# A change to a kernel

A Trainium2 kernel in raw Bass. Each change is traced through the code before it is run; then its result is given, and at the end why.

## The inputs

The reference program's inputs, by name, type and shape:

~~~text
x: float32 [16, 128, 256]
ctx_2048: float32 [16, 128, 256]
mask_BxSxS2_ff0: float32 [16, 128, 128]
g_xattn: float32 [4]
g_ffn: float32 [4]
L0_xattn_Wq: float32 [512, 256]
L0_xattn_Wk: float32 [256, 64]
L0_xattn_Wv: float32 [256, 64]
L0_xattn_Wsk: float32 [256, 64]
L0_xattn_Wsv: float32 [256, 64]
L0_xattn_Wo: float32 [256, 256]
L0_ffn_router_w: float32 [8, 256]
L0_ffn_w1: float32 [8, 256, 128]
L0_ffn_w2: float32 [8, 256, 128]
L0_ffn_w3: float32 [8, 128, 256]
L1_xattn_gamma: float32 []
L1_ffn_gate_w: float32 [8, 256]
L1_ffn_expert_w: float32 [8, 256, 256]
L1_ffn_expert_b: float32 [8, 256]
L2_xattn_wq: float32 [256, 256]
L2_xattn_bq: float32 [256]
L2_xattn_wk: float32 [256, 256]
L2_xattn_bk: float32 [256]
L2_xattn_wv: float32 [256, 256]
L2_xattn_bv: float32 [256]
L2_xattn_wo: float32 [256, 256]
L2_xattn_bo: float32 [256]
L2_ffn_factors: float32 [8, 256, 256]
L2_ffn_bias: float32 [256]
L3_ffn_w12: float32 [8, 256, 256]
L3_ffn_w3: float32 [8, 256, 128]
L3_ffn_router_w: float32 [8, 256]
L3_ffn_expert_bias: float32 [8]
L3_ffn_sw1: float32 [1024, 256]
L3_ffn_sw2: float32 [1024, 256]
L3_ffn_sw3: float32 [256, 1024]
~~~

## The kernel

This version passes the check below. Parts that the changes do not touch are left out, as marked.

~~~python
import numpy as np
from contextlib import ExitStack
import concourse.bass as bass
from concourse import mybir
F32 = mybir.dt.float32
BF16 = mybir.dt.bfloat16
F32R = mybir.dt.float32r
U32 = mybir.dt.uint32
ALU = mybir.AluOpType
ACT = mybir.ActivationFunctionType
AX = mybir.AxisListType
NB = 16
T = 128
C = 256
NC = C // 128
# ... lines 16 to 19 left out
NQB = T // QB
# ... lines 21 to 23 left out
KEYS_T = [64, 64, 128, 128]
KEYS_Q = [(0, 32), (0, 64), (0, 96), (32, 96)]
FILLS_Q = [(0, 0, 4), (1, 0, 4), (2, 0, 2), (2, 2, 2), (3, 0, 2), (3, 2, 2)]
FILLS_T = [(0, 2), (1, 2), (2, 0), (2, 1), (3, 0), (3, 1)]
TOP_E = 8
class Flag:
    def __init__(self, sem, per, credit=0, base=0):
        self.sem, self.per, self.credit = sem, per, base + credit
        self.given = credit
    def at(self, item, k):
        return item * self.per + (k + self.credit)
def bass_program(nc, a, out, n_stages=8):
    ctx = ExitStack()
    with ctx:
        def sb(name, shape, dt=F32):
            return ctx.enter_context(nc.sbuf_tensor(name, shape, dt))
        def sem(name):
            return ctx.enter_context(nc.semaphore(name))
        def flag(name, per, credit=0):
            return Flag(sem(name), per, credit)
        psum = ctx.enter_context(nc.psum_tensor("psum", [128, 8 * 512], F32))
        def bank(n, k=1):
            return psum[:, 512 * n:512 * (n + k)]
        x = sb("x", [128, NB, C])
# ... lines 48 to 54 stand in the diff
        stats = sb("stats", [128, 4, 6])
        mv = sb("mv", [128, 4, 2])
        veps = sb("veps", [128, 4, 1])
# ... lines 58 to 60 left out
        xnT = sb("xnT", [128, 2, NC, 2 * T])
        zero_ready = sem("zero_ready")
        waited = sem("waited")
        w_attn = sb("w_attn", [128, 2560])
        w0x = w_attn[:, 0:768].rearrange("p (c n) -> p c n", c=NC)
        w0c = w_attn[:, 768:1536].rearrange("p (c n) -> p c n", c=NC)
        w0o = w_attn[0:64, 1536:2560].rearrange("p (g n) -> p g n", g=G0)
        ext0 = sb("ext0", [128, HK0 * sum(2 * k for k in KEYS_T)], BF16)
        mxq0 = sb("mxq0", [128, 128], BF16)
        ohq0 = sb("ohq0", [128, 128], BF16)
        ctxT = sb("ctxT", [128, 2, NC, T])
# ... lines 72 to 81 left out
        PT = sb("PT", [128, 12 * 512])
        rden = sb("rden", [128, 512])
        bc_sb = sb("bc_sb", [128, 512])
        sel0 = sb("sel0", [128, 64])
# ... lines 86 to 89 left out
        v0 = arena[:, 10240:14080].rearrange("p (s c w) -> p s c w", s=2, c=3)
        w1a = arena[:, 0:4096].rearrange("p (e c v m) -> p e c v m", e=TOP_E, c=NC, v=2)
        w1b = arena[:, 4096:6144].rearrange("p (e n) -> p e n", e=TOP_E)
        w3e = arena[:, 6144:10240].rearrange("p (c n) -> p c n", c=NC)
        w7a = arena[:, 0:8192].rearrange("p (e c v m) -> p e c v m", e=16, c=NC, v=2)
        w7b = arena[:, 8192:12288].rearrange("p (e n) -> p e n", e=16)
        wr = sb("wr", [128, 3, NC, TOP_E])
        iota8 = sb("iota8", [128, TOP_E])
        ebias = sb("ebias", [96, TOP_E * C], BF16)
        ones96 = sb("ones96", [96, 128], BF16)
        sbias = sb("sbias", [128, TOP_E])
        staging = PT[:, 0:4096]
        half = sb("half", [128, 2, 9])
        lg = sb("lg", [128, 2, TOP_E])
        sg8 = sb("sg8", [128, 2, TOP_E])
        sel8 = sb("sel8", [128, 2, TOP_E])
# ... lines 106 to 109 left out
        th = sb("th", [128, 2, 8])
# ... lines 111 to 124 left out
        sel2s = sb("sel2s", [68, 128])
        v2_ready = sem("v2_ready")
        sel2 = sb("sel2", [96, 8, 128], BF16)
# ... lines 128 to 138 left out
        bkc = sb("bkc", [128, 4])
        rows4 = sb("rows4", [128, 5, C])
        qwT = sb("qwT", [128, 2, NC, C], BF16)
        qw = sb("qw", [128, 2, 2, C], BF16)
        wsc = sb("wsc", [128, 4, 2, 2])
        diag = staging[:, 1024:1536].rearrange("p (n m) -> p n m", n=4)
        onesf = sb("onesf", [128, 128])
        qsc = sb("qsc", [128, 2, 4])
        qt_f = sb("qt_f", [128, C])
# ... lines 148 to 154 left out
        v4_ready = sem("v4_ready")
# ... lines 156 to 161 left out
        fsum = kv_f[:].rearrange("p s c k -> p (s c k)").rearrange("p (c n) -> p c n", c=NC)
        fb = sb("fb", [128, C])
        gs5 = sb("gs5", [128, 1])
        qo = sb("qo", [128, C], BF16)
        qoT = sb("qoT", [128, NC, T], BF16)
        with nc.sbuf_tensor("q_parts", [128, 2, H0, R0], BF16) as q_parts:
# ... lines 168 to 176 stand in the diff
        w_loaded = [sem(f"w_loaded{k}") for k in range(8)]
        prep_w = Flag(sem("prep_w"), 0)
        f = {}
        shared = {}
        def stage_flags(s, names, n_items=NB):
            for n, per, credit in names:
                count = NB // 2 if n[-1] in "01" else NB if (n, per, credit) in LN else n_items
# ... lines 184 to 189 left out
        def give(eng, keys):
            for key in keys:
                fl = f.get(key)
                if fl and fl.given and (key[1], fl.given) not in given:
                    given.add((key[1], fl.given))
                    eng.sem_inc(fl.sem, fl.given)
# ... lines 196 to 226 left out
        ends[0] = (x_done.sem, NB)
        for s in (1, 3, 5, 7):
            fl = f[s, "acc"]
            ends[s] = (fl.sem, fl.at(NB // 2, 0))
        for n, s in enumerate((2, 4, 6)):
            ends[s] = (x_done.sem, NB * (n + 2))
        block = ctx.enter_context(nc.Block())
        def items(eng, front, back, n=NB, unroll=2):
# ... lines 235 to 237 left out
                    back(i * unroll + u, u % 2, lambda v=u: front(i * unroll + (v + 1), (v + 1) % 2, i + (v + 1) // 2))
            for b in range(n - unroll, n):
                nxt = (lambda v=b: front(v + 1, (v + 1) % 2, (v + 1) // 2)) if b + 1 < n else (lambda: None)
# ... lines 241 to 252 stand in the diff
                    load(i * 2 + (u + 2), u)
        def ln_stats(s, dve, b, slot, i4):
            F = lambda n: f[s, n]
# ... lines 256 to 259 left out
        def ln_apply(s, dve, b, i4, out_):
            F = lambda n: f[s, n]
            dve.wait_ge(F("rstd").sem, F("rstd").at(b, 1))
            nc.vector.tensor_scalar(out_, x[:, b], mv[:, i4, 0:1], rstd[:, i4], ALU.subtract, ALU.mult).then_inc(F("xn").sem, 1)
        def rstd_step(st, pool):
            F = lambda n: f[st, n]
            def rs(b, s):
                pool.wait_ge(F("mv").sem, F("mv").at(b, 1))
                plain(pool)
                nc.gpsimd.tensor_scalar(veps[:, s], mv[:, s, 1:2], EPS_LN, None, ALU.add).then_inc(F("veps").sem, 1)
# ... lines 270 to 278 left out
        def split3(V, eng, src, dst, res, fl, item, k0=0):
            if V is nc.gpsimd:
                plain(eng)
            V.tensor_copy(dst(0), src).then_inc(fl.sem, 1)
            eng.wait_ge(fl.sem, fl.at(item, k0 + 1))
            V.tensor_tensor(res, src, dst(0), ALU.subtract).then_inc(fl.sem, 1)
            eng.wait_ge(fl.sem, fl.at(item, k0 + 2))
            if V is nc.gpsimd:
                plain(eng)
            V.tensor_copy(dst(1), res).then_inc(fl.sem, 1)
            eng.wait_ge(fl.sem, fl.at(item, k0 + 3))
            V.tensor_tensor(dst(2), res, dst(1), ALU.subtract).then_inc(fl.sem, 1)
# ... lines 291 to 301 left out
        def s0_dve(dve):
# ... lines 303 to 306 left out
            def split(b, s):
                P = F("parts")
# ... lines 309 to 312 left out
                V.tensor_copy(qp(0, 3), qv.unsqueeze(2).to_broadcast([128, H0, 3, D0])).then_inc(P.sem, 1)
# ... lines 314 to 316 left out
                V.tensor_copy(kp(0), kf).then_inc(P.sem, 1)
                V.tensor_copy(kp(1), kf)
                V.tensor_copy(kp(5), kf)
                dve.wait_ge(P.sem, P.at(b, 1))
                V.tensor_tensor(rv, qv, qp(0, 1).rearrange("p h o d -> p h (o d)"), ALU.subtract).then_inc(P.sem, 1)
                dve.wait_ge(P.sem, P.at(b, 2))
                V.tensor_tensor(kr, kf, kp(0), ALU.subtract).then_inc(P.sem, 1)
                dve.wait_ge(P.sem, P.at(b, 3))
                V.tensor_copy(qp(1, 2), rv.unsqueeze(2).to_broadcast([128, H0, 2, D0])).then_inc(P.sem, 1)
                dve.wait_ge(P.sem, P.at(b, 4))
                V.tensor_copy(kp(2), kr)
                V.tensor_copy(kp(3), kr).then_inc(P.sem, 1)
                dve.wait_ge(P.sem, P.at(b, 5))
                V.tensor_tensor(qp(5, 1).rearrange("p h o d -> p h (o d)"), rv, qp(1, 1).rearrange("p h o d -> p h (o d)"), ALU.subtract)
                dve.wait_ge(P.sem, P.at(b, 6))
                V.tensor_tensor(kp(4), kr, kp(3), ALU.subtract).then_inc(P.sem, 1)
# ... lines 333 to 336 left out
                V.tensor_copy(vv[:, 0:2], kvv).then_inc(P.sem, 1)
            def finish(p):
                wait("pv", p, 1)
                V.reciprocal(rden[64:72], bank(3)[64:72]).then_inc(F("rden").sem, 1)
# ... lines 341 to 343 left out
                V.tensor_tensor(oT0[:].rearrange("p g (b q) -> p b g q", b=NQB), bank(3)[0:64].rearrange("p (b g q) -> p b g q", b=NQB, g=G0),
                                bc_sb[0:64].rearrange("p (b g q) -> p b g q", b=NQB, g=G0), ALU.mult).then_inc(F("oT").sem, 1)
            def update(p):
                wait("y", p, 1)
                V.scalar_tensor_tensor(x[:, p], bank(2)[:, 0:C], gates[:, 0:1], x[:, p], ALU.mult, ALU.add).then_inc(x_done.sem, 1)
            def first():
# ... lines 350 to 355 stand in the diff
                for k, (qb, j, m) in enumerate(FILLS_Q):
                    w = 2 * KEYS_Q[qb][1]
                    wait("sq", b, k + 1)
                    src = bank(4 + 2 * (k % 2), 2).rearrange("p (e c) -> p e c", e=2)[:, :, 0:m * w].rearrange("p e (j w) -> p e j w", w=w)
                    V.tensor_reduce(mx0[:, qb, j:j + m].rearrange("p j e -> p e j"), src, axis=AX.X, op=ALU.max, negate=True).then_inc(F("mx").sem, 1)
                wait("mx", b, 6)
                split3(V, dve, mx0[:].rearrange("p q j e -> p (q j e)"), lambda r: mxp0[:, r], mxr0[:], F("mparts"), b)
# ... lines 363 to 365 left out
                V.tensor_copy(mxq0[0:96, :], bank(2).bitcast(BF16)[0:96, 0:128]).then_inc(F("mxT").sem, 1)
# ... lines 367 to 375 left out
        def s0_act(act):
# ... lines 377 to 380 left out
            def copy_xnT(b, s):
                wait("xnT_psum", b, 1)
                A.copy(xnT[:, s, :, 0:T], bank(0)[:, 0:C].rearrange("p (c t) -> p c t", c=NC)).then_inc(F("xnT").sem, 1)
# ... lines 384 to 390 left out
            def body(p, b, n, s, turn, turn_b):
                wait("kT_psum", b, 1)
                A.copy(kT0[:], bank(1).bitcast(BF16).rearrange("p (j c t) -> p j c t", j=4, c=2)).then_inc(F("qkT").sem, 1)
                for k in range(2):
                    wait("qT_psum", b, k + 1)
                    src = bank(1 + (k + 1) % 2).bitcast(BF16).rearrange("p (j g b q) -> p j b g q", j=2, g=G0, b=NQB)
                    A.copy(qT0[:, 2 * k], src[:, 0])
                    A.copy(qT0[:, 2 * k + 1], src[:, 1]).then_inc(F("qkT").sem, 1)
# ... lines 399 to 407 left out
        def s0_pe(pe):
# ... lines 409 to 454 left out
            def body(p, b, n, s, turn, turn_b):
                if p is not None:
                    values(p, 1 - s, (0, 1))
                P = F("parts")
# ... lines 459 to 477 left out
                for k, (qb, j0, m) in enumerate(FILLS_Q):
                    k0, w = KEYS_Q[qb]
# ... lines 480 to 500 left out
                nc.tensor.transpose(bank(2).bitcast(BF16)[0:96, 0:128], mxp0[:].rearrange("p a r -> p (a r)"), identb[:]).then_inc(F("mxT_psum").sem, 1)
# ... lines 502 to 520 left out
                    t.then_inc(F("st").sem, 1)
# ... lines 522 to 535 left out
                output(p)
            pipeline(pe, first, body, last)
# ... lines 538 to 543 stand in the diff
            for u in range(2):
                ln_apply(st, dve, 2 * p + u, 2 * s + u, xn[:, s, u])
        def ff_front_pe(st, pe, p, s):
            F = lambda n: f[st, n]
            pe.wait_ge(F("xn").sem, F("xn").at(2 * p + 1, 1))
            for c in range(NC):
# ... lines 550 to 552 left out
        def ff_front_act(st, act, p, s):
            F = lambda n: f[st, n]
            act.wait_ge(F("xnT_psum").sem, F("xnT_psum").at(p, 1))
            nc.scalar.copy(xnT[:, s], bank(0).rearrange("p (c t) -> p c t", c=NC)).then_inc(F("xnT").sem, 1)
# ... lines 557 to 567 left out
        def router_dve(st, dve, p):
# ... lines 569 to 576 left out
            def settle(back=0):
                dve.wait_ge(R.sem, R.at(p, k[0] - back))
            dve.wait_ge(F("lg_psum").sem, F("lg_psum").at(p, 1))
            V.tensor_copy(lg[:], bank(1)[:, 0:16].rearrange("p (u e) -> p u e", u=2)).then_inc(F("lg").sem, 1)
            src = lg
            dve.wait_ge(F("lg").sem, F("lg").at(p, 1))
            if st == 7:
# ... lines 584 to 588 left out
                src = sel8
# ... lines 590 to 633 left out
        def glu_pe(st, pe):
            F = lambda n: f[st, n]
            MM = nc.tensor.matmul
            wa, wb, n = (w1a, w1b, 8) if st == 1 else (w7a, w7b, 16)
            def front(p, s, turn):
                ff_front_pe(st, pe, p, s)
            def back(p, s, nxt):
                router_pe(st, pe, p, s)
                for j in range(n + 1):
                    if j < n:
                        pe.wait_ge(F("h").sem, F("h").at(p, j - 1))
                        for v in range(2):
                            for c in range(NC):
                                t = MM(bank(2 + j % 2)[:, 256 * v:256 * (v + 1)], wa[:, j, c, v], xnT[:, s, c], start=(c == 0), stop=(c == NC - 1))
                        t.then_inc(F("up").sem, 1)
                    if j == n // 2:
                        nxt()
                    if j > 0:
                        i = j - 1
                        pe.wait_ge(F("h").sem, F("h").at(p, i + 1))
                        if i < 8:
                            pe.wait_ge(F("acc").sem, F("acc").at(p, i - 1 if (st == 1 or i >= 2) else -1))
                        elif i == 8:
                            pe.wait_ge(F("acc").sem, F("acc").at(p, 0))
                        for u in range(2):
                            o = bank(4 + i % 2 if i < 8 else 6)[:, C * u:C * (u + 1)]
                            if i < 8:
                                t = MM(o, hT[:, i % 2, T * u:T * (u + 1)], wb[:, i], start=True, stop=True)
                            else:
                                t = MM(o, hT[:, i % 2, T * u:T * (u + 1)], wb[:, i], start=(i == 8 and u == 0), stop=(i == n - 1), skip_group_check=True)
                        t.then_inc(F("y").sem, 1)
            items(pe, front, back, n=NB // 2)
# ... lines 666 to 680 left out
        def glu_dve(st, dve):
# ... lines 682 to 686 left out
            def back(p, s, nxt):
# ... lines 688 to 693 left out
                for j in range(n + 1):
                    if j < n:
                        dve.wait_ge(F("silu").sem, F("silu").at(p, j + 1))
                        dve.wait_ge(F("y").sem, F("y").at(p, j - 1))
                        V.tensor_tensor(hT[:, j % 2], sil[:, j % 2], bank(2 + j % 2)[:, 256:512], ALU.mult).then_inc(F("h").sem, 1)
                    if 0 < j <= 8:
                        i = j - 1
                        dve.wait_ge(F("y").sem, F("y").at(p, i + 1))
                        if i > 0:
                            dve.wait_ge(acc.sem, acc.at(p, i))
# ... lines 704 to 709 stand in the diff
                    V.scalar_tensor_tensor(x[:, bass.ds(2 * p, 2)], bank(6).rearrange("p (u c) -> p u c", u=2), gates[:, 7:8], x[:, bass.ds(2 * p, 2)],
                                           ALU.mult, ALU.add).then_inc(acc.sem, 1)
            items(dve, front, back, n=NB // 2)
        def s3_pe(pe):
            F = lambda n: f[3, n]
            MM = nc.tensor.matmul
            def front(p, s, turn):
                ff_front_pe(3, pe, p, s)
            def back(p, s, nxt):
                router_pe(3, pe, p, s)
                for j in range(4):
                    if j == 2:
                        nxt()
                    pe.wait_ge(F("acc").sem, F("acc").at(p, 4 * j - 4))
                    for u in range(2):
                        o = bank(2 + 2 * (j % 2) + u)
                        for c in range(NC):
                            MM(o, xnT[:, s, c, T * u:T * (u + 1)], w3e[:, c, 512 * j:512 * (j + 1)], start=(c == 0), stop=False)
                        t = MM(o, ones96[:], ebias[:, 512 * j:512 * (j + 1)], start=False, stop=True)
                    t.then_inc(F("y").sem, 1)
            items(pe, front, back, n=NB // 2)
# ... lines 731 to 737 left out
        def s3_dve(dve):
# ... lines 739 to 741 left out
            def back(p, s, nxt):
# ... lines 743 to 745 left out
                for j in range(4):
                    dve.wait_ge(F("y").sem, F("y").at(p, j + 1))
                    for e in range(2):
                        for u in range(2):
# ... lines 750 to 752 left out
                            nc.vector.scalar_tensor_tensor(x[:, 2 * p + u], bank(2 + 2 * (j % 2) + u)[:, C * e:C * (e + 1)], cw[:, u, 2 * j + e:2 * j + e + 1],
                                                           x[:, 2 * p + u], ALU.mult, ALU.add).then_inc(acc.sem, 1)
# ... lines 755 to 774 left out
        def s5_dve(dve):
# ... lines 776 to 779 left out
            def back(p, s, nxt):
                nxt()
                xs = x[:, bass.ds(2 * p, 2)]
                V.tensor_tensor(xs, xs, fb[:].unsqueeze(1).to_broadcast([128, 2, C]), ALU.add).then_inc(F("bias").sem, 1)
                dve.wait_ge(F("bias").sem, F("bias").at(p, 1))
                dve.wait_ge(F("y").sem, F("y").at(p, 1))
                V.scalar_tensor_tensor(xs, bank(2 + s).rearrange("p (u c) -> p u c", u=2), gs5[:], xs, ALU.mult, ALU.add).then_inc(F("acc").sem, 1)
            items(dve, front, back, n=NB // 2)
        POS_Q, POS_K = (0, 1, 0, 1, 0, 2), (0, 0, 1, 1, 2, 0)
        def s2_sp(sp):
# ... lines 790 to 802 left out
            for u in range(2):
                sp.wait_ge(c_out[u], 16 * (NB // 2))
# ... lines 805 to 810 stand in the diff
            with sp.Fori(0, NB // 2 - 1) as i:
                for u in range(2):
                    b, n = i * 2 + u, i * 2 + (u + 2)
                    store_q(n, u, i + 1)
                    sp.wait_ge(F("st").sem, F("st").at(b, 4))
# ... lines 816 to 819 left out
        def s2_pool(pool):
            F = lambda n: f[2, n]
            P = nc.gpsimd
            rs = rstd_step(2, pool)
            def lay(b, s, turn, wait=True):
# ... lines 825 to 831 left out
                P.tensor_copy(v2b[:, s, :, 64:640].rearrange("p l (h w) -> p l h w", h=4)[:, :, :, 0:16], raw[:, :, 4:8]).then_inc(F("v").sem, 1)
            P.memset(tail, 0.0).then_inc(v2_ready, 1)
            P.memset(rd2[:], 0.0).then_inc(v2_ready, 1)
# ... lines 835 to 852 left out
        def s2_dve(dve):
# ... lines 854 to 857 left out
            def operands(b, s):
                ln_apply(2, dve, b, s, xn[:, s, 0])
                P = F("parts")
# ... lines 861 to 868 left out
                V.scalar_tensor_tensor(q_tmp[64:128], bank(3)[64:128, C:2 * C], gg[64:128], bc_sb[64:128, 0:C], ALU.mult, ALU.mult).then_inc(F("on").sem, 1)
# ... lines 870 to 875 left out
            def body(p, b, n, s, turn, turn_b):
                if n is not None:
                    ln_stats(2, dve, n, None, s)
                for k in range(4):
                    wait("sq", b, k + 1)
                    V.tensor_reduce(mx2[:, k // 2, 4 * (k % 2):4 * (k % 2) + 4], bank(4 + 2 * (k % 2), 2).rearrange("p (h l) -> p h l", h=4),
                                    axis=AX.X, op=ALU.max, negate=True).then_inc(F("mx").sem, 1)
# ... lines 883 to 901 left out
                    act.wait_ge(F("st").sem, F("st").at(b, k + 1))
                    nc.scalar.activation(PT[:, 1024 * k:1024 * (k + 1)], bank(4 + 2 * (k % 2), 2), ACT.Exp, scale=0.25).then_inc(F("p").sem, 1)
            pipeline(act, lambda: act.wait_ge(v2_ready, 2), body, lambda p, s: sums(p), ahead=2)
        def s2_pe(pe):
# ... lines 906 to 922 left out
            def spread(p):
                wait("rden", p, 1)
                MM(bank(2)[:, 0:C], sel2s[0:68], rd2[:], start=True, stop=True).then_inc(F("bc_psum").sem, 1)
            def body(p, b, n, s, turn, turn_b):
# ... lines 927 to 949 left out
                for k in range(4):
# ... lines 951 to 954 left out
                    for j in range(2):
                        h = 2 * k + j
                        for lt in range(2):
                            o = bank(4 + 2 * (k % 2) + j)[:, 256 * lt:256 * (lt + 1)]
                            MM(o, sel2[:, h], mxq2[:], start=True, stop=False)
                            t = MM(o, kop[:, s, h, 128 * lt:128 * (lt + 1)], qop[:, s, h], start=False, stop=True)
                    t.then_inc(F("st").sem, 1)
            def last(p, s):
# ... lines 963 to 1021 stand in the diff
                sp.dma_start(ctxT[:, s], a["ctxT"][:, b]).then_inc(F(f"ctx_loaded{s}").sem, 16)
                sp.dma_start(msk[:, s, 0], a["mask"][:, b]).then_inc(F(f"msk_loaded{s}").sem, 16)
                sp.dma_start(msk[:, s, 1], a["maskT"][:, b]).then_inc(F(f"msk_loaded{s}").sem, 16)
            load(0, 0)
            load(1, 1)
            with sp.Fori(0, NB // 2 - 1) as i:
# ... lines 1028 to 1032 left out
        def s4_pool(pool):
            F = lambda n: f[4, n]
            P = nc.gpsimd
            rs = rstd_step(4, pool)
            def split(b, s, turn, wait=True):
# ... lines 1038 to 1040 left out
                    pool.wait_ge(F("st").sem, F("st").at(b, -2))
                    plain(pool)
                P.tensor_copy(mskp[:, s, :, 0], msk[:, s]).then_inc(F("msk").sem, 1)
                pool.wait_ge(F("msk").sem, F("msk").at(b, 1))
                P.tensor_tensor(mskp[:, s, :, 1], msk[:, s], mskp[:, s, :, 0].bitcast(F32), ALU.subtract).then_inc(F("msk").sem, 1)
# ... lines 1046 to 1053 left out
        def s4_dve(dve):
# ... lines 1055 to 1062 left out
            def scale(b, s):
                wait("q_psum", b, 1)
                D = F("qdve")
                V.scalar_tensor_tensor(q_tmp[:], bank(1)[:, 0:C], qsc[:, s, 1:2], rows4[:, 3], ALU.mult, ALU.mult).then_inc(D.sem, 1)
# ... lines 1067 to 1081 left out
                t.then_inc(F("on").sem, 1)
# ... lines 1083 to 1160 left out
        def s4_pe(pe):
# ... lines 1162 to 1220 left out
            def body(p, b, n, s, turn, turn_b):
# ... lines 1222 to 1237 left out
                nc.tensor.transpose(bank(2).bitcast(BF16)[0:48, 0:128], mxp4[:].rearrange("p r h -> p (r h)"), identb[:]).then_inc(F("mxT_psum").sem, 1)
# ... lines 1239 to 1249 left out
                    t.then_inc(F("st").sem, 1)
# ... lines 1251 to 1268 left out
        def s6_sp(sp):
            F = lambda n: f[6, n]
            def load(b, s):
                sp.dma_start(ctxT[:, s], a["ctxT"][:, b]).then_inc(F(f"ctx_loaded{s}").sem, 16)
# ... lines 1273 to 1278 stand in the diff
                    load(i * 2 + (u + 2), u)
        sgm = PT[:, 0:1024].rearrange("p (s n m) -> p s n m", s=2, n=2)
        def s6_dve(dve):
# ... lines 1282 to 1285 left out
            def back(b, s, nxt):
                nxt()
                dve.wait_ge(F("y").sem, F("y").at(b, 1))
                nc.vector.scalar_tensor_tensor(x[:, b], bank(4 + s)[:, 0:C], gates[:, 3:4], x[:, b], ALU.mult, ALU.add).then_inc(x_done.sem, 1)
# ... lines 1290 to 1298 left out
        def s6_pe(pe):
            F = lambda n: f[6, n]
            MM = nc.tensor.matmul
            def front(b, s, turn):
                pe.wait_ge(F("xn").sem, F("xn").at(b, 1))
                pe.wait_ge(F(f"ctx_loaded{s}").sem, F(f"ctx_loaded{s}").at(turn, 32))
# ... lines 1305 to 1307 left out
            def back(b, s, nxt):
                nxt()
                pe.wait_ge(F("s").sem, F("s").at(b, 1))
                pe.wait_ge(x_done.sem, b + (3 * NB - 1))
# ... lines 1312 to 1316 left out
        c_parts = Flag(sem("c_parts"), 4)
        c_out = [sem("c_out0"), sem("c_out1")]
        def ctx_pipeline(pool, fetch):
# ... lines 1320 to 1333 left out
            with pool.Fori(1, NB // 2 - 1) as i:
                for u in range(2):
                    one(i * 2 + u, u, i, False, False)
            for u in range(2):
# ... lines 1338 to 1364 stand in the diff
            sp.dma_start(out, x[:]).then_inc(done, 16)
# ... lines 1366 to 1382 stand in the diff
            give(act, [(0, "p")])
            s0_act(act)
            for s, prog in enumerate((None, lambda: glu_act(1, act), lambda: s2_act(act), lambda: s3_act(act), lambda: s4_act(act),
# ... lines 1386 to 1448 stand in the diff
                s6_dve(dve)
            if n_stages > 7:
                stage_over(dve, 7)
# ... lines 1452 to 1458 stand in the diff
                fetch(0, 0)
                fetch(1, 1)
                ctx_pipeline(pool, fetch)
            for s in range(1 if n_stages > 2 else 0, n_stages):
                stage_over(pool, s)
                if s == 2:
# ... lines 1465 to 1470 stand in the diff
                    nc.gpsimd.memset(v4, 0.0).then_inc(v4_ready, 1)
                    pool.wait_ge(v4_ready, 1)
                    for g in range(4):
                        t = nc.gpsimd.memset(v4[:, :, :, 69 * g + 64:69 * g + 65], 1.0)
                    t.then_inc(v4_ready, 1)
# ... lines 1476 to 1498 stand in the diff
        return ((u + 0x7FFF + ((u >> 16) & 1)) >> 16).astype(np.uint16)
    def back(bits):
        return (bits.astype(np.uint32) << 16).view(np.float32)
    def chunks(w):
        return np.ascontiguousarray(w.reshape(NC, 128, -1).transpose(1, 0, 2))
    d = {}
    d["x"] = np.ascontiguousarray(inp["x"].transpose(1, 0, 2))
# ... lines 1506 to 1542 left out
    def units(gate, value, down):
        up = np.stack([gate, value], 2).reshape(-1, NC, 128, 2, 128).transpose(2, 0, 1, 3, 4)
        return up.reshape(128, -1), down.transpose(1, 0, 2).reshape(128, -1)
    up, down = units(inp["L0_ffn_w1"], inp["L0_ffn_w2"], inp["L0_ffn_w3"])
    d["w13"] = np.ascontiguousarray(np.concatenate([up, down, chunks(inp["L1_ffn_expert_w"].transpose(2, 0, 1).reshape(C, -1)).reshape(128, -1)], 1))
    w12 = inp["L3_ffn_w12"].transpose(0, 2, 1)
    s1, s2 = (inp[n].reshape(8, 128, C).transpose(0, 2, 1) for n in ("L3_ffn_sw1", "L3_ffn_sw2"))
    down = np.concatenate([inp["L3_ffn_w3"].transpose(0, 2, 1), inp["L3_ffn_sw3"].T.reshape(8, 128, C)])
    d["w7"] = np.ascontiguousarray(np.concatenate(units(np.concatenate([w12[:, :, :128], s1]), np.concatenate([w12[:, :, 128:], s2]), down), 1))
# ... lines 1552 to 1560 stand in the diff
    sel[0:4, 64:] = np.repeat(np.eye(4), 16, 1)
    sel[64:, 0:64] = np.repeat(np.eye(4), 16, 1)
    d["sel2s"] = sel
    sel = np.zeros((96, 8, 128), np.float32)
# ... lines 1565 to 1599 left out
~~~

## The check

Each version is built for the chip and then run in the instruction-level simulator with its race detector on. The run must end, and the outputs must be finite and agree with the reference within bounds. A version can fail by a data race, a semaphore race, a deadlock, NaN or inf, wrong values, a read of memory that it has not written, or a refusal by the build. The simulator fills memory that was never written with NaN and refuses most reads of bytes that still belong to an earlier tile.

## Change 1, to the kernel above

~~~diff
--- before.py
+++ after.py
@@ -48,7 +48,8 @@
         ident = sb("ident", [128, 128])
         identb = sb("identb", [128, 128], BF16)
         gates = sb("gates", [128, 9])
-        loaded_x = sem("loaded_x")
+        loaded_x = [sem("loaded_x0"), sem("loaded_x1")]
+        loaded_later = sem("loaded_later")
         loaded_c = sem("loaded_c")
         gates_ready = sem("gates_ready")
         x_done = Flag(sem("x_done"), 1)
@@ -168,9 +169,14 @@
             kop = q_parts[:].rearrange("p s h r -> p (s h r)")[0:96].rearrange("p (s h n) -> p s h n", s=2, h=8)
         mskp = sb("mskp", [128, 2, 2, 2, T], F32R)
         ident_r = sb("ident_r", [128, 128], F32R)
-        eb_f = PT[0:96, 0:2048]
-        eb_r = PT[0:96, 2048:4096]
-        eb_b = PT[0:96, 4096:5120].bitcast(BF16)
+        eb_n = sb("eb_n", [128, 16])
+        eb_r = sb("eb_r", [128, 16])
+        eb_p = sb("eb_p", [128, 3, 16], BF16)
+        eb_in, eb_out, eb_loaded = sem("eb_in"), sem("eb_out"), sem("eb_loaded")
+        eb_split = Flag(sem("eb_split"), 5, 1)
+        factors = PT[:, 2048:6144]
+        fsum_ready = sem("fsum_ready")
+        escr = nc.dram_tensor("escr", (3, TOP_E * C), BF16, kind="Internal").ap()
         kscr = nc.dram_tensor("kscr", (NB, 3, 128, C), BF16, kind="Internal").ap()
         qscr = nc.dram_tensor("qscr", (2, 3, 128, C), BF16, kind="Internal").ap()
         ends = {}
@@ -241,12 +247,13 @@
                 back(b, b % 2, nxt)
         def plain(eng):
             eng.sem_inc(waited, 1)
+        def s0_sp_first(sp):
+            for b in range(2):
+                sp.dma_start(ctxT[:, b], a["ctxT"][:, b]).then_inc(f[0, f"ctx_loaded{b}"].sem, 16)
         def s0_sp(sp):
             F = lambda n: f[0, n]
             def load(b, s):
                 sp.dma_start(ctxT[:, s], a["ctxT"][:, b]).then_inc(F(f"ctx_loaded{s}").sem, 16)
-            load(0, 0)
-            load(1, 1)
             with sp.Fori(0, NB // 2 - 1) as i:
                 for u in range(2):
                     sp.wait_ge(F("qkv_psum").sem, F("qkv_psum").at(i * 2 + u, 1))
@@ -350,6 +357,7 @@
                 ln_stats(0, dve, 0, None, 0)
                 ln_apply(0, dve, 0, 0, xn[:, 0, 0])
                 split(0, 0)
+                dve.wait_ge(loaded_x[1], 16)
             def body(p, b, n, s, turn, turn_b):
                 if n is not None:
                     ln_stats(0, dve, n, None, 1 - s)
@@ -538,6 +546,57 @@
         def stage_over(eng, s):
             if s > 0:
                 eng.wait_ge(*ends[s - 1])
+        MAGIC = 1.5 * 2 ** 23
+        def quant(dve, src, dst, sc, tmp, fl, item, k0, amax_done=False):
+            V = nc.vector
+            def settle(k):
+                dve.wait_ge(fl.sem, fl.at(item, k0 + k))
+            V.tensor_reduce(sc[:, 0:1], src, axis=AX.X, op=ALU.max, apply_absolute_value=True).then_inc(fl.sem, 1)
+            settle(1)
+            V.tensor_scalar(sc[:, 1:2], sc[:, 0:1], 1.0 / 127.0, 1e-8, ALU.mult, ALU.max).then_inc(fl.sem, 1)
+            settle(2)
+            V.reciprocal(sc[:, 2:3], sc[:, 1:2]).then_inc(fl.sem, 1)
+            settle(3)
+            V.tensor_scalar(tmp, src, sc[:, 2:3], 127.0, ALU.mult, ALU.min).then_inc(fl.sem, 1)
+            settle(4)
+            V.tensor_scalar(tmp, tmp, -127.0, MAGIC, ALU.max, ALU.add).then_inc(fl.sem, 1)
+            settle(5)
+            V.tensor_scalar(dst, tmp, MAGIC, None, ALU.subtract).then_inc(fl.sem, 1)
+        wq_n = staging[:, 0:1024].rearrange("p (w o c) -> p w o c", w=2, o=2)
+        wprep = Flag(sem("wprep"), 0)
+        wprep_pe = sem("wprep_pe")
+        def s4_weight_quant(dve, n):
+            w, o = n // 2, n % 2
+            k = 7 * n
+            if n == 0:
+                dve.wait_ge(w_loaded[4], 16)
+            else:
+                dve.wait_ge(wprep.sem, k)
+            quant(dve, wq_n[:, w, o], qw[:, w, o], wsc[:, n].rearrange("p a b -> p (a b)"), qt_f[:], wprep, 0, k)
+            nc.vector.tensor_scalar(diag[:, n], ident[:], wsc[:, n].rearrange("p a b -> p (a b)")[:, 1:2], None, ALU.mult).then_inc(wprep.sem, 1)
+        def s4_weights_dve(dve):
+            V = nc.vector
+            k = 28
+            dve.wait_ge(wprep_pe, 1)
+            V.tensor_scalar(rows4[:, 3], bank(1)[:, 0:256], 0.25, None, ALU.mult)
+            V.tensor_scalar(rows4[:, 4], bank(1)[:, 256:512], gates[:, 2:3], None, ALU.mult)
+            V.tensor_scalar(rows4[:, 0], rows4[:, 0], 0.25, None, ALU.mult)
+            V.tensor_scalar(rows4[:, 2], rows4[:, 2], gates[:, 2:3], None, ALU.mult)
+            for w in range(2):
+                t = V.tensor_copy(qwT[:, w], bank(2 + w).bitcast(BF16)[:, 0:512].rearrange("p (c o) -> p c o", c=2))
+            t.then_inc(wprep.sem, 1)
+            k += 1
+            dve.wait_ge(wprep.sem, k)
+            return k
+        def s4_weights_pe(pe):
+            pe.wait_ge(wprep.sem, 28)
+            for w in range(2):
+                for o in range(2):
+                    nc.tensor.matmul(bank(1)[:, 256 * w + 128 * o:256 * w + 128 * (o + 1)], onesf[:], diag[:, 2 * w + o], start=True, stop=True)
+                    for c in range(2):
+                        t = nc.tensor.transpose(bank(2 + w).bitcast(BF16)[:, 256 * c + 128 * o:256 * c + 128 * (o + 1)], qw[:, w, o, 128 * c:128 * (c + 1)], identb[:])
+            t.then_inc(wprep_pe, 1)
+            pe.wait_ge(wprep.sem, 29)
         def ff_front_dve(st, dve, p, s):
             for u in range(2):
                 ln_stats(st, dve, 2 * p + u, None, 2 * s + u)
@@ -704,6 +763,9 @@
                         for u in range(2):
                             t = V.scalar_tensor_tensor(x[:, 2 * p + u], bank(4 + i % 2)[:, C * u:C * (u + 1)], cw[:, u, i:i + 1], x[:, 2 * p + u], ALU.mult, ALU.add)
                         t.then_inc(acc.sem, 1)
+                if st == 1 and n_stages > 4 and type(p) is int and p >= NB // 2 - 2:
+                    for q in range(2):
+                        s4_weight_quant(dve, 2 * (p - NB // 2 + 2) + q)
                 if st == 7:
                     dve.wait_ge(F("y").sem, F("y").at(p, 16))
                     dve.wait_ge(acc.sem, acc.at(p, 8))
@@ -805,6 +867,7 @@
             for b in range(2):
                 load_k(b, b)
                 load_v(b, b)
+            stage_over(sp, 2)
             for b in range(2):
                 store_q(b, b, 0)
                 load_q(b, b, 0)
@@ -963,59 +1026,6 @@
                 values(p, s, range(8))
                 spread(p)
             pipeline(pe, lambda: None, body, last, ahead=2)
-        MAGIC = 1.5 * 2 ** 23
-        def quant(dve, src, dst, sc, tmp, fl, item, k0, amax_done=False):
-            V = nc.vector
-            def settle(k):
-                dve.wait_ge(fl.sem, fl.at(item, k0 + k))
-            V.tensor_reduce(sc[:, 0:1], src, axis=AX.X, op=ALU.max, apply_absolute_value=True).then_inc(fl.sem, 1)
-            settle(1)
-            V.tensor_scalar(sc[:, 1:2], sc[:, 0:1], 1.0 / 127.0, 1e-8, ALU.mult, ALU.max).then_inc(fl.sem, 1)
-            settle(2)
-            V.reciprocal(sc[:, 2:3], sc[:, 1:2]).then_inc(fl.sem, 1)
-            settle(3)
-            V.tensor_scalar(tmp, src, sc[:, 2:3], 127.0, ALU.mult, ALU.min).then_inc(fl.sem, 1)
-            settle(4)
-            V.tensor_scalar(tmp, tmp, -127.0, MAGIC, ALU.max, ALU.add).then_inc(fl.sem, 1)
-            settle(5)
-            V.tensor_scalar(dst, tmp, MAGIC, None, ALU.subtract).then_inc(fl.sem, 1)
-        wq_n = staging[:, 0:1024].rearrange("p (w o c) -> p w o c", w=2, o=2)
-        wprep = Flag(sem("wprep"), 0)
-        wprep_pe = sem("wprep_pe")
-        def s4_weights_dve(dve):
-            dve.wait_ge(v4_ready, 2)
-            k = 0
-            for w in range(2):
-                for o in range(2):
-                    n = 2 * w + o
-                    if k:
-                        dve.wait_ge(wprep.sem, k)
-                    quant(dve, wq_n[:, w, o], qw[:, w, o], wsc[:, n].rearrange("p a b -> p (a b)"), qt_f[:], wprep, 0, k)
-                    k += 6
-                    V = nc.vector
-                    V.tensor_scalar(diag[:, n], ident[:], wsc[:, n].rearrange("p a b -> p (a b)")[:, 1:2], None, ALU.mult).then_inc(wprep.sem, 1)
-                    k += 1
-            dve.wait_ge(wprep_pe, 1)
-            V.tensor_copy(ident_r[:], ident[:])
-            V.tensor_scalar(rows4[:, 3], bank(1)[:, 0:256], 0.25, None, ALU.mult)
-            V.tensor_scalar(rows4[:, 4], bank(1)[:, 256:512], gates[:, 2:3], None, ALU.mult)
-            V.tensor_scalar(rows4[:, 0], rows4[:, 0], 0.25, None, ALU.mult)
-            V.tensor_scalar(rows4[:, 2], rows4[:, 2], gates[:, 2:3], None, ALU.mult)
-            for w in range(2):
-                t = V.tensor_copy(qwT[:, w], bank(2 + w).bitcast(BF16)[:, 0:512].rearrange("p (c o) -> p c o", c=2))
-            t.then_inc(wprep.sem, 1)
-            k += 1
-            dve.wait_ge(wprep.sem, k)
-            return k
-        def s4_weights_pe(pe):
-            pe.wait_ge(wprep.sem, 28)
-            for w in range(2):
-                for o in range(2):
-                    nc.tensor.matmul(bank(1)[:, 256 * w + 128 * o:256 * w + 128 * (o + 1)], onesf[:], diag[:, 2 * w + o], start=True, stop=True)
-                    for c in range(2):
-                        t = nc.tensor.transpose(bank(2 + w).bitcast(BF16)[:, 256 * c + 128 * o:256 * c + 128 * (o + 1)], qw[:, w, o, 128 * c:128 * (c + 1)], identb[:])
-            t.then_inc(wprep_pe, 1)
-            pe.wait_ge(wprep.sem, 29)
         def s4_sp(sp):
             F = lambda n: f[4, n]
             def load(b, s):
@@ -1273,6 +1283,7 @@
                 sp.dma_start(cnat[:, s], a["ctx"][:, b]).then_inc(F(f"ctx_loaded{s}").sem, 16)
             load(0, 0)
             load(1, 1)
+            stage_over(sp, 6)
             with sp.Fori(0, NB // 2 - 1) as i:
                 for u in range(2):
                     sp.wait_ge(F("y").sem, F("y").at(i * 2 + u, 1))
@@ -1338,27 +1349,35 @@
                 one(NB - 2 + u, u, NB // 2 - 1, False, True)
         @block.sync
         def _(sp):
-            for q in range(4):
-                sp.dma_start(x[:, 4 * q:4 * q + 4], a["x"][:, 4 * q:4 * q + 4]).then_inc(loaded_x, 16)
+            sp.dma_start(x[:, 0:2], a["x"][:, 0:2]).then_inc(loaded_x[0], 16)
+            for t, name in ((w0x, "w0x"), (w0c, "w0c")):
+                sp.dma_start(t, a[name]).then_inc(loaded_c, 16)
+            s0_sp_first(sp)
+            sp.dma_start(w0o, a["w0o"]).then_inc(loaded_c, 16)
+            sp.dma_start(x[:, 2:NB], a["x"][:, 2:NB]).then_inc(loaded_x[1], 16)
             sp.dma_start(arena[:, 0:10240], a["w13"]).then_inc(w_loaded[1], 16)
+            for t, name in ((wr, "wr"), (iota8, "iota8"), (sel2s, "sel2s"), (sbias, "sbias"), (bkc, "bkc"), (fb, "fb")):
+                sp.dma_start(t[:], a[name]).then_inc(loaded_later, 16)
+            sp.dma_start(rows4[:, 0:3], a["rows4"]).then_inc(loaded_later, 16)
+            sp.dma_start(sel2[:], a["sel2"].bitcast(BF16)).then_inc(loaded_later, 16)
             s0_sp(sp)
+            if n_stages > 1:
+                stage_over(sp, 1)
+                sp.dma_start(wq_n, a["w4n"].rearrange("p (w o c) -> p w o c", w=2, o=2)).then_inc(w_loaded[4], 16)
             if n_stages > 2:
-                stage_over(sp, 2)
                 s2_sp(sp)
                 sp.dma_start(wkT, a["wkT"]).then_inc(w_loaded[3], 16)
                 sp.dma_start(wvT, a["wvT"]).then_inc(w_loaded[3], 16)
                 sp.dma_start(sel4, a["sel4"].bitcast(BF16)).then_inc(w_loaded[3], 16)
             if n_stages > 3:
                 stage_over(sp, 3)
-                sp.dma_start(staging[:, 0:1024], a["w4n"]).then_inc(w_loaded[4], 16)
+                sp.dma_start(factors, a["w5"]).then_inc(w_loaded[5], 16)
             if n_stages > 4:
                 stage_over(sp, 4)
                 s4_sp(sp)
                 stage_over(sp, 5)
                 sp.dma_start(arena[:, 0:12288], a["w7"]).then_inc(w_loaded[7], 16)
-                sp.dma_start(staging, a["w5"]).then_inc(w_loaded[5], 16)
             if n_stages > 6:
-                stage_over(sp, 6)
                 s6_sp(sp)
             sp.wait_ge(*ends[n_stages - 1])
             done = sem("stored")
@@ -1366,17 +1385,13 @@
             sp.wait_ge(done, 16)
         @block.scalar
         def _(act):
-            n = 0
-            for t, name in ((ident, "ident"), (gates, "gates"), (w0x, "w0x"), (w0c, "w0c"), (w0o, "w0o"), (wr, "wr"), (iota8, "iota8"), (sel0, "sel0"), (sel2s, "sel2s"),
-                            (sbias, "sbias"), (bkc, "bkc"), (fb, "fb")):
+            for t, name in ((ident, "ident"), (gates, "gates"), (sel0, "sel0")):
                 act.dma_start(t[:], a[name]).then_inc(loaded_c, 16)
-            act.dma_start(rows4[:, 0:3], a["rows4"]).then_inc(loaded_c, 16)
-            for t, name in ((ext0, "ext0"), (mxq0, "mxq0"), (ohq0, "ohq0"), (sel2, "sel2")):
-                act.dma_start(t[:], a[name].bitcast(BF16)).then_inc(loaded_c, 16)
             for s in range(2):
                 act.dma_start(q_parts[:, s], a["q_const"].bitcast(BF16)).then_inc(loaded_c, 16)
                 act.dma_start(k_parts[:, s], a["k_const"].bitcast(BF16)).then_inc(loaded_c, 16)
-            act.dma_start(eb_f, a["eb"]).then_inc(loaded_c, 16)
+            for t, name in ((ohq0, "ohq0"), (mxq0, "mxq0"), (ext0, "ext0")):
+                act.dma_start(t[:], a[name].bitcast(BF16)).then_inc(loaded_c, 16)
             act.wait_ge(loaded_c, LOADS_0)
             A = nc.scalar
             A.activation(gates[:, 0:8], gates[:, 0:8], ACT.Tanh).then_inc(gates_ready, 1)
@@ -1386,63 +1401,58 @@
                                       lambda: s5_act(act), lambda: s6_act(act), lambda: glu_act(7, act))):
                 if 0 < s < n_stages:
                     stage_over(act, s)
+                    if s == 1:
+                        act.wait_ge(loaded_later, LOADS_1)
                     prog()
         @block.vector
         def _(dve):
             V = nc.vector
-            dve.wait_ge(loaded_c, LOADS_0)
-            dve.wait_ge(loaded_x, 64)
             V.memset(minus_half[:], -0.5)
-            V.memset(v0, 0.0)
+            V.memset(v0[:, 0], 0.0)
             V.memset(qpad[:], 0.0)
             V.memset(onesf[:], 1.0)
             V.memset(ones96[:], 1.0)
             V.memset(mxq2[:], 0.0)
             V.memset(mxq4[:], 0.0)
             V.memset(dl[:], 0.0)
-            V.memset(th[:], 0.0)
-            V.tensor_copy(identb[:], ident[:]).then_inc(zero_ready, 1)
-            dve.wait_ge(zero_ready, 1)
+            V.memset(th[:], 0.0).then_inc(zero_ready, 1)
+            dve.wait_ge(zero_ready, 2)
             for h in range(HK0):
                 V.memset(v0[:, :, :, 73 * h + 64:73 * h + 65], 1.0)
             give(dve, [(s, n) for s in (1, 3, 5, 7) for n in ("h", "acc", "lg")])
+            dve.wait_ge(loaded_c, LOADS_0)
+            dve.wait_ge(loaded_x[0], 16)
             G = prep_w
-            V.tensor_copy(eb_b, eb_f).then_inc(G.sem, 1)
-            dve.wait_ge(G.sem, 1)
-            V.tensor_copy(ebias[0:32], eb_b[0:32])
-            V.tensor_tensor(eb_r, eb_f, eb_b, ALU.subtract).then_inc(G.sem, 1)
-            dve.wait_ge(G.sem, 2)
-            V.tensor_copy(eb_b, eb_r).then_inc(G.sem, 1)
-            dve.wait_ge(G.sem, 3)
-            V.tensor_copy(ebias[32:64], eb_b[32:64])
-            V.tensor_tensor(ebias[64:96], eb_r[64:96], eb_b[64:96], ALU.subtract).then_inc(G.sem, 1)
-            dve.wait_ge(G.sem, 4)
+            V.tensor_copy(identb[:], ident[:])
             dve.wait_ge(gates_ready, 1)
             V.tensor_scalar(half[:, 0], gates[:], 0.5, None, ALU.mult)
             V.tensor_scalar(half[:, 1], gates[:], -0.5, None, ALU.mult)
             V.tensor_scalar(gs5[:], gates[:, 6:7], float(8.0 ** -0.5), None, ALU.mult)
-            V.tensor_scalar(fb[:], fb[:], gates[:, 6:7], None, ALU.mult)
             V.tensor_tensor(gg[:], gates[:, 1:2], gates[:, 8:9], ALU.mult).then_inc(G.sem, 1)
-            dve.wait_ge(G.sem, 5)
+            dve.wait_ge(G.sem, 1)
             s0_dve(dve)
             if n_stages > 1:
                 stage_over(dve, 1)
+                dve.wait_ge(loaded_later, LOADS_1)
                 glu_dve(1, dve)
             if n_stages > 2:
                 stage_over(dve, 2)
+                if n_stages > 4:
+                    s4_weights_dve(dve)
                 s2_dve(dve)
             if n_stages > 3:
                 stage_over(dve, 3)
                 s3_dve(dve)
             if n_stages > 4:
                 stage_over(dve, 4)
-                dve.wait_ge(w_loaded[4], 16)
-                s4_weights_dve(dve)
+                V.tensor_copy(ident_r[:], ident[:]).then_inc(G.sem, 1)
+                dve.wait_ge(G.sem, 2)
+                dve.wait_ge(v4_ready, 2)
                 s4_dve(dve)
             if n_stages > 5:
                 stage_over(dve, 5)
-                dve.wait_ge(w_loaded[5], 16)
-                V.tensor_reduce(fsum.rearrange("p c n -> p (c n)"), staging.rearrange("p (r m) -> p m r", r=8), axis=AX.X, op=ALU.add).then_inc(G.sem, 1)
+                V.tensor_scalar(fb[:], fb[:], gates[:, 6:7], None, ALU.mult).then_inc(G.sem, 1)
+                dve.wait_ge(G.sem, 3)
                 s5_dve(dve)
             if n_stages > 6:
                 stage_over(dve, 6)
@@ -1452,7 +1462,19 @@
                 glu_dve(7, dve)
         @block.gpsimd
         def _(pool):
-            pool.wait_ge(zero_ready, 1)
+            P = nc.gpsimd
+            P.memset(v0[:, 1], 0.0).then_inc(zero_ready, 1)
+            pool.wait_ge(zero_ready, 2)
+            if n_stages > 3:
+                pool.dma_start(eb_n[:], a["eb"]).then_inc(eb_in, 16)
+                P.memset(ebias[:].bitcast(F32), 0.0).then_inc(eb_split.sem, 1)
+                pool.wait_ge(eb_in, 16)
+                split3(P, pool, eb_n[:], lambda r: eb_p[:, r], eb_r[:], eb_split, 0)
+                pool.wait_ge(eb_split.sem, 5)
+                pool.dma_start(escr.rearrange("r (p n) -> p r n", p=128), eb_p[:]).then_inc(eb_out, 16)
+                pool.wait_ge(eb_out, 16)
+                for r in range(3):
+                    pool.dma_start(ebias[32 * r:32 * r + 1], escr[r:r + 1]).then_inc(eb_loaded, 16)
             if n_stages > 2:
                 def fetch(b, u):
                     pool.dma_start(cnat[:, u], a["ctx"][:, b]).then_inc(c_in[u], 16)
@@ -1465,6 +1487,12 @@
                     s2_pool(pool)
                 elif s == 4:
                     s4_pool(pool)
+                    pool.wait_ge(w_loaded[5], 16)
+                    fv = factors.rearrange("p (r c n) -> p r c n", r=8, c=NC)
+                    P.tensor_copy(fsum, fv[:, 0]).then_inc(fsum_ready, 1)
+                    for k in range(1, 8):
+                        pool.wait_ge(fsum_ready, k)
+                        P.tensor_tensor(fsum, fsum, fv[:, k], ALU.add).then_inc(fsum_ready, 1)
                 else:
                     pool_stage(s, pool)
                 if s == 3:
@@ -1476,23 +1504,27 @@
         @block.tensor
         def _(pe):
             pe.wait_ge(loaded_c, LOADS_0)
-            pe.wait_ge(prep_w.sem, 5)
+            pe.wait_ge(prep_w.sem, 1)
             give(pe, [(1, "y")])
             s0_pe(pe)
-            for s, prog in enumerate((None, lambda: glu_pe(1, pe), lambda: s2_pe(pe), lambda: s3_pe(pe), lambda: (s4_weights_pe(pe), s4_pe(pe)),
+            for s, prog in enumerate((None, lambda: glu_pe(1, pe), lambda: (s4_weights_pe(pe) if n_stages > 4 else None, s2_pe(pe)), lambda: s3_pe(pe), lambda: s4_pe(pe),
                                       lambda: s5_pe(pe), lambda: s6_pe(pe), lambda: glu_pe(7, pe))):
                 if 0 < s < n_stages:
                     stage_over(pe, s)
                     if s in (1, 3):
                         pe.wait_ge(w_loaded[1], 16)
+                        pe.wait_ge(loaded_later, LOADS_1)
+                    if s == 3:
+                        pe.wait_ge(eb_loaded, 48)
                     if s == 4:
                         pe.wait_ge(w_loaded[3], 48)
                     if s == 5:
-                        pe.wait_ge(prep_w.sem, 6)
+                        pe.wait_ge(fsum_ready, 8)
                     if s == 7:
                         pe.wait_ge(w_loaded[7], 16)
                     prog()
-LOADS_0 = 16 * (12 + 1 + 4 + 4 + 1)
+LOADS_0 = 16 * (2 + 1 + 3 + 4 + 3)
+LOADS_1 = 16 * 8
 def layouts(inp):
     def bf16(v):
         u = np.ascontiguousarray(v, np.float32).view(np.uint32).astype(np.uint64)
@@ -1552,9 +1584,7 @@
     d["wr"] = np.ascontiguousarray(np.stack([chunks(inp[n].T) for n in ("L0_ffn_router_w", "L1_ffn_gate_w", "L3_ffn_router_w")], 1))
     d["iota8"] = np.ascontiguousarray(np.broadcast_to(np.arange(8, dtype=np.float32), (128, 8)))
     d["sbias"] = np.ascontiguousarray(np.broadcast_to(inp["L3_ffn_expert_bias"], (128, 8)))
-    eb = np.zeros((96, TOP_E * C), np.float32)
-    eb[0:96:32] = inp["L1_ffn_expert_b"].reshape(-1)
-    d["eb"] = eb
+    d["eb"] = np.ascontiguousarray(inp["L1_ffn_expert_b"].reshape(128, 16))
     d["ctx"] = np.ascontiguousarray(inp["ctx_2048"].transpose(1, 0, 2))
     d["ctxT16"] = np.ascontiguousarray(inp["ctx_2048"].reshape(NB, 8, 16, 2, 128).transpose(4, 0, 3, 1, 2).reshape(128, NB, 256))
     sel = np.zeros((68, 128), np.float32)
~~~

### Trace

1. Hunks in order.
- `loaded_x` becomes two semaphores, and `loaded_later` is new.
- New `eb_n`, `eb_r`, `eb_p`, `eb_*` semaphores, `factors = PT[:, 2048:6144]`, `fsum_ready` and DRAM `escr`. The old `eb_*` views of PT go.
- The `ctxT` preloads move to `s0_sp_first`. DVE `first()` waits on `loaded_x[1]`.
- `quant` and the s4 weight code move up and are split into `s4_weight_quant` (end of stage 1), `s4_weights_dve` and `s4_weights_pe` (start of stage 2, banks 1 to 3).
- `stage_over(sp, 2)` moves behind `load_k`/`load_v`; `stage_over(sp, 6)` moves behind the first stage 6 loads.
- The SP and ACT load lists are reordered, and w4n and w5 load earlier.
- DVE start: `zero_ready` needs 2, `v0` is cleared by two engines, and prep_w counts become 1, 2, 3.
- Pool builds `ebias` through `escr` and sums the factors into `fsum` after `s4_pool`. PE waits change, as do `LOADS_0`, `LOADS_1` and the "eb" layout.

2. Load counts. `loaded_c`: SP gives w0x, w0c, w0o (3). ACT gives ident, gates, sel0 (3), the q/k constants (4), and ohq0, mxq0, ext0 (3). That is 13, and `16 * (2 + 1 + 3 + 4 + 3)` is 208 = 13 * 16. `loaded_later`: six names, rows4 and sel2 make 8, and `LOADS_1` is 128. All waits ask for the full total, so no partial completion can satisfy them. ACT, DVE and PE wait for LOADS_1 before stage 1. The printed Pool code reads none of those eight tensors.

3. x. `loaded_x[0]` covers x[:, 0:2]. `first()` touches item 0 only, then waits for `loaded_x[1]` before body 0 takes stats of item 1 and later items. No printed access to x[:, 2:] comes earlier.

4. zero_ready. DVE increments on `V.memset(th[:], 0.0)`, Pool on `P.memset(v0[:, 1], 0.0)`. Both wait for 2, the sum of the only two printed increments. The ones memset into both slots of v0 follows the wait, so it is ordered behind Pool's zeros. Pool formerly inherited the loads through this semaphore. Now it does not, but its early printed reads are `eb_n`, guarded by `eb_in`, and context data fetched under c_in.

5. prep_w. identb copy, half, gs5, then gg increments to 1; PE waits 1. The increment sits on a later DVE instruction than the identb copy, so it covers it. Stage 4 makes 2 (`ident_r`), stage 5 makes 3 (`fb`), each awaited by DVE. Could PE read `ident_r` too early, now that its wait on wprep 29 sits in stage 2? The PE lines of stage 4 are left out. The Q scores need DVE's xn and q parts, which follow `dve.wait_ge(G.sem, 2)`, so a use in the scores is ordered.

6. ebias. The memset of the F32 view gives eb_split 1. `Flag(..., 5, 1)` makes `at(0, 1)` = 2, met by memset plus first copy. The subtraction gives 3, the copy 4 and the last subtraction 5, and `pool.wait_ge(eb_split.sem, 5)` covers all. The store views escr as p, r, n with 128 * 16 = 2048 columns, matching eb_p [128, 3, 16]. `eb_out` 16 is awaited before the reads back, as the Trainium skill's DMA page requires (completion semaphore, not queue order). Three loads give 48, and PE waits 48 before stage 3. Rows 0, 32 and 64 hold the three parts and the others zero, so ones96 sums them to the bias as before. The host layout reshape(128, 16) flattens in the same order.

7. Quantisation in stage 1. The count is n = NB // 2 = 8, so the tail of `items` runs python ints 6 and 7; in Fori p is not an int. p = 6 gives n = 0, 1; p = 7 gives n = 2, 3. Each adds 6 + 1 increments: waits at 7, 14, 21, ending at 28. First wait: w_loaded[4] 16, whose DMA SP issues after `stage_over(sp, 1)`, so stage 0's use of PT is over. Nothing SP waits on there needs DVE's later stage 1 work, so no cycle arises. Whether stage 1 keeps anything of its own in PT[:, 0:1536] is left out.

8. Does `ends[1]` cover the last two quants? No: acc reaches its end before them. ACT in stage 2 overwrites PT[:, 0:1024] and then 1024:2048, the latter holding diag. It waits for F("st"), which PE gives in `s2_pe`, after `s4_weights_pe` waited for wprep 28 and issued its diag matmuls. The tensor page states that matmuls complete in program order, so the st increment covers those reads.

9. Banks 1 to 3 at the start of stage 2. PE has passed acc's end, behind DVE's last read of banks 1 to 3 in stage 1. DVE evacuates after wprep_pe 1 and increments wprep to 29; PE waits for 29 before `s2_pe`. No two engines meet on a bank there. rows4 columns 0 and 2 are scaled once, and rows4 has arrived by stage 1.

10. SP prefetch. load_k and load_v follow the c_out waits, so kscr is written. `kop` is a view of q_parts, last used in stage 0, which SP has waited out. The raw V target is left out. For stage 6, ctxT and cnat are loaded after `stage_over(sp, 5)`, when stage 4 is finished, and stage 5's printed lines touch neither.

11. factors. w5 lands in PT[:, 2048:6144] after `stage_over(sp, 3)`, so the exps of stage 2 (PT 0:4096) are over. Stage 4 would collide only if its exps pass column 2048. mxp4 gives 48 = 3 * 16 rows, so 16 heads by 128 columns fill 2048 exactly; the ACT lines are left out, but the offset fits. Stage 6's sgm is 0:1024, clear of it.

12. fsum. Pool writes it after `s4_pool`: copy to 1, seven adds with a wait before each, ending at 8, and PE waits for 8 in stage 5. The view r, c, n matches the old sum over r of m. The weak place: `fsum` is a view of `kv_f`, and formerly it was written only after stage 4 ended. Pool's own stage 4 work (masks and rstd) may run ahead of the other engines on the last items. If stage 4 uses kv_f on DVE, ACT or PE, nothing printed orders Pool's copy behind it. If `kv_f` serves only an earlier stage, it is safe. The printed lines show no kv_f access in stage 4, so no fault is established.

13. Weighing. Counts, semaphore totals, scratch round trip and bank handovers all close. The riskiest new access is Pool's write of fsum in stage 4; no printed line conflicts with it, and `pe.wait_ge(fsum_ready, 8)` closes its reader. Next comes PT reuse in stage 1, closed towards stage 2 by `pe.wait_ge(wprep.sem, 28)`. The forecast is a pass, with a data race on kv_f or PT as the main alternative.

Verdict before the run: it passes the check (chance of passing: 64 in 100).

### Result

The version failed with a data race.

~~~text
RaceCondition: Single-core race (core 0)
WRITE(q_parts) without proper synchronization with prior op WRITE(eb_n) that updates eb_in to 16, but this WRITE only waited on eb_in >= 0. Both are SDMA packets (numbered per (queue, engine) ring, over the whole run, in the order their producers registered them): prior is packets on SWDGE queue 0 (qPoolDynamic) engines 0,1,2,3,4,5,6,7,8,9,10,11,12,13,14,15 (#0 on engine 0); current is packets on HWDGE queue of Activation (qActDynamicHW) engines 0,1,2,3,4,5,6,7,8,9,10,11,12,13,14,15 (#5 on engine 0): different DMA queues, and nothing but a waited semaphore orders packets across queues. Remedy: [cut]
Prior Instruction I-4414 :  PL DMACopy wait:S[zero_ready]>=2 out=[dt.float32@eb_n_set:[[16, 128], [1, 16]]] in=[dt.float32@in_eb_set:[[16, 128], [1, 16]]] queue=qPoolDynamic mode=Copy oob_is_err=True cce_op=AluOpType.bypass single_packet=False ant_dge_precooked=False  update:S[eb_in]+=16
Current Instruction I-346 : ACT DMACopy out=[dt.bfloat16@q_parts_set+2048:[[4096, 128], [1, 2048]]] in=[dt.bfloat16@in_q_const_set:[[2048, 128], [1, 2048]]] queue=qActDynamicHW mode=Copy oob_is_err=True cce_op=AluOpType.bypass single_packet=False ant_dge_precooked=True  update:S[loaded_c]+=16
~~~

## Trying a fix

The message names two DMAs on shared bytes: Pool's load of `eb_n` (I-4414) and the Activation load of `q_parts` slot 1 (I-346, offset 2048 BF16 elements, byte 4096). The remedy text is cut. `q_parts` holds 4096 BF16 elements, 8192 bytes per partition, and its `with` ends before `mskp` is allocated, so later tensors reuse it: `mskp` takes 4096 bytes and `ident_r` 512. The change's `eb_n`, `eb_r` and `eb_p` follow from about byte 4608, inside slot 1. Pool waits only for `zero_ready`, and stage 0 still needs those constants, so another wait alone would not do. The scratch needs bytes idle at the start. `rows4[:, 3:5]` is first written, in printed lines, by `s4_weights_dve`; it adds no SBUF. That writer then waits for `eb_loaded` 48, which follows Pool's last use. `mskp` and `ident_r` are written only in stage 4.

~~~diff
--- before.py
+++ after.py
@@ -170,7 +170,7 @@
         mskp = sb("mskp", [128, 2, 2, 2, T], F32R)
         ident_r = sb("ident_r", [128, 128], F32R)
-        eb_n = sb("eb_n", [128, 16])
-        eb_r = sb("eb_r", [128, 16])
-        eb_p = sb("eb_p", [128, 3, 16], BF16)
+        eb_n = rows4[:, 3, 0:16]
+        eb_r = rows4[:, 3, 16:32]
+        eb_p = rows4[:, 4, 0:24].bitcast(BF16).rearrange("p (r n) -> p r n", r=3)
         eb_in, eb_out, eb_loaded = sem("eb_in"), sem("eb_out"), sem("eb_loaded")
         eb_split = Flag(sem("eb_split"), 5, 1)
@@ -1439,4 +1439,5 @@
                 stage_over(dve, 2)
                 if n_stages > 4:
+                    dve.wait_ge(eb_loaded, 48)
                     s4_weights_dve(dve)
                 s2_dve(dve)
~~~

The views take 16 and 16 F32 columns of row 3 and 24 of row 4, which is 48 BF16 values. The `rows4` load covers rows 0 to 2 only. Pool issues the three `eb_loaded` DMAs after `eb_out`, so DVE's wait for 48 orders the later writes of rows 3 and 4, and Pool's chain needs nothing from stage 1. The remaining risks are a left-out early use of those rows and a hidden race, chiefly Pool's write of `fsum` in stage 4. Chance of passing: 70 in 100.

The patched version passed the check.

The pass confirms that the reported overlap is gone and that the hand-over of `rows4` rows 3 and 4 is ordered; it was not run on a chip. The patch cures the fault. It gives up some freedom: DVE now waits for `eb_loaded` 48 too before `s4_weights_dve`. The choice of those rows rested on printed lines, since other uses could be left out. Neither hunk was tested alone, so the need for the wait is not proven by a run.

## Why change 1 failed

The rule that decides the case is that DMAs on different queues are ordered only by a waited semaphore; it is in the message and in the Trainium skill's DMA page. Before the change, what protected these bytes was the order of the stages, held by the semaphore waits of `stage_over`: the tensors behind the `with` block were first written in stage 4, after the last use through `kop` in stage 2, and the bias work had its space in PT. Neither increment of `zero_ready` now follows `loaded_c`.

The chip could be harmed too (not run): either the constants overwrite the bias before it is used, or the bias work overwrites constants in slot 1.

The trace in hindsight. No step asked where the new tensors lie in SBUF. Step 1 listed `eb_n`, `eb_r` and `eb_p` as new, and step 6 followed the bias chain by name and semaphore, assuming each name had bytes of its own. The printed line `with nc.sbuf_tensor("q_parts", ...)` differs from `sb(...)`, which enters the tensor into the lasting `ctx`; the change puts the new tensors after that block.

Step 4 held the other half: "Pool formerly inherited the loads through this semaphore." It closed on `eb_in`, which guards the read of `eb_n` but not the write against earlier traffic on those bytes. The 4608 bytes taken by `mskp` and `ident_r` follow from their printed shapes; the message gives the exact row of `q_parts`, but the printed code already shows that it holds at least 4096 BF16 elements: `kop` splits it into 2 slots of 8 heads, and `s2_pe` reads 256 columns of each. Its early release was visible too.

Step 10 asked when the bytes of `q_parts` were last used before the prefetch into `kop`, but not which later buffers share them. Step 13 was wrong to name Pool's write of `fsum` as the riskiest new access: the early write of `eb_n` was the one without an ordering. Step 12's doubt about `kv_f` is not the reported fault; the patched version keeps that code unchanged and passes.

To carry over. When a change adds a buffer after a scoped allocation has been released, work out whose bytes it can inherit, and check its first write against every use of the released tensor, views such as `kop` included. An early writer needs more care than the stage 4 buffers that shared those bytes safely.
